# A change to a kernel

A Trainium2 kernel in raw Bass. Each change is traced through the code before it is run; then its result is given, and at the end why.

## The inputs

The reference program's inputs, by name, type and shape:

~~~text
L0_attn_x: float32 [16, 256, 128]
L0_attn_Wq: float32 [128, 128]
L0_attn_Wk: float32 [8, 128]
L0_attn_Wv: float32 [8, 128]
L0_ffn_sW1: float32 [1, 128, 512]
L0_ffn_sb1: float32 [1, 512]
L0_ffn_sW2: float32 [1, 512, 128]
L0_ffn_sb2: float32 [1, 128]
L0_ffn_rW1: float32 [15, 128, 256]
L0_ffn_rb1: float32 [15, 256]
L0_ffn_rW2: float32 [15, 256, 128]
L0_ffn_rb2: float32 [15, 128]
L0_ffn_gW: float32 [128, 15]
L0_ffn_gb: float32 [15]
L1_attn_Wq: float32 [128, 128]
L1_attn_bq: float32 [128]
L1_attn_Wk: float32 [128, 128]
L1_attn_bk: float32 [128]
L1_attn_Wv: float32 [128, 128]
L1_attn_bv: float32 [128]
L1_attn_Wo: float32 [128, 128]
L1_attn_bo: float32 [128]
L1_ffn_router_w: float32 [8, 128]
L1_ffn_gate_w: float32 [8, 512, 128]
L1_ffn_up_w: float32 [8, 512, 128]
L1_ffn_down_w: float32 [8, 128, 512]
~~~

## The kernel

This version passes the check below. Parts that the changes do not touch are left out, as marked.

~~~python
from contextlib import ExitStack
import numpy as np
import concourse.bass as bass
from concourse import mybir
F32 = mybir.dt.float32
F32R = mybir.dt.float32r
BF16 = mybir.dt.bfloat16
ALU = mybir.AluOpType
ACT = mybir.ActivationFunctionType
AX_X = mybir.AxisListType.X
P = 128
D = 128
# ... lines 13 to 33 left out
ROUNDS = 8
# ... lines 35 to 39 left out
def build(nc, A, out):
    GD = nc.dram_tensor("gates_t", (16, NTOK), F32, kind="Internal").ap()
    MD = nc.dram_tensor("masks_t", (NE1, NTOK), F32, kind="Internal").ap()
    with ExitStack() as ctx:
# ... lines 44 to 156 left out
        numbers = sorted(s.num for s in sems.values())
# ... lines 158 to 166 left out
        L0_PAIRS = 2 * ROUNDS
        def block(i, phase, cur=False, prev=None, nxt=None, tail=None):
            is_a, is_b, is_m = phase == "A", phase == "B", phase == "M"
            prev_is, nxt_is = prev is not None, nxt is not None
            tok0 = i * CH
            chunk = xT[:, bass.ds(tok0, CH)]
            has_tail = tail is not None
            own_tail = has_tail and is_a and not cur
            if is_a:
                def shares(n, of):
                    return [-(-n * (m + 1) // of) + (-n * m // of) for m in range(of)]
                n_steps = shares(TILES0, F_ROUNDS) + shares(L0_PAIRS, ROUNDS - F_ROUNDS)
                is_f = [r < F_ROUNDS for r in range(ROUNDS)]
            else:
                n_steps = [4] * ROUNDS
                is_f = [False] * ROUNDS
            n_rounds = 0 if phase == "E" else ROUNDS
            def steps_of(r):
                base = sum(n_steps[(F_ROUNDS if is_a and r >= F_ROUNDS else 0):r])
                return list(enumerate(range(base, base + n_steps[r])))
            order = [(1, -1)] if prev_is else []
            for r in range(n_rounds):
                if is_a and not is_f[r]:
                    for k, u in steps_of(r):
                        order += [(0, u - 1)] if u else []
                        order += [(1, r - 1)] if k == 1 and cur else []
                    if r == ROUNDS - 1:
                        order += [(0, L0_PAIRS - 1)]
                elif cur and r:
                    order += [(1, r - 1)]
            turn_order = [q for q in order if q[0] == 1]
            def odd_before(pair):
                return sum(1 for q in order[:order.index(pair)] if q[1] % 2 == 1)
            slots = []
            if is_a:
                for u in range(-LEAD, L0_PAIRS):
                    if u + LEAD < L0_PAIRS:
                        slots += [("M", 2 * (u + LEAD)), ("M", 2 * (u + LEAD) + 1)]
                    if u >= 0:
                        slots += [("X", 2 * u), ("X", 2 * u + 1)]
            placed = {}
            def place(r, names, steps=range(ROUNDS)):
                for k, name in zip(steps, names):
                    placed[r, k] = name
            of_prev = ("o1_0", "o1_1", "att1", "y1")
            of_cur = ("qk1_1", "qk1_2", "qk1_3", "v1")
            in_tail = ("o0_0", "o0_1", "o0_2", "o0_3", "ln", "logits", "masks")
            if is_a:
                at = {"q0_0": 15, "q0_1": 21, "q0_2": 23, "q0_3": 27, "k0": 29, "v0": 31}
                if cur:
                    at |= {"qk1_1": 3, "v1": 5, "qk1_2": 13, "qk1_3": 25}
                if prev_is:
                    at |= {"o1_0": 9, "o1_1": 10, "att1": 11, "y1": 12}
                if has_tail and cur:
                    at |= {"o0_0": 1, "o0_1": 2, "o0_2": 7, "o0_3": 8, "ln": 17, "logits": 18, "masks": 20}
                step_of_tile = {t: (r, k) for r in range(F_ROUNDS) for k, t in steps_of(r)}
                placed = {step_of_tile[t]: name for name, t in at.items()}
                if nxt_is and cur:
# ... lines 225 to 239 stand in the diff
                if own_tail:
                    uses += list(in_tail)
                uses += ["qkn"] if nxt_is else []
            else:
                if is_m:
                    uses += ["total"]
# ... lines 246 to 252 stand in the diff
            of_layer0 = [name for name in projections if name[:2] != "qk"]
            def parts_free(act, name):
                n = projections.index(name)
                if n:
                    before = projections[n - 1]
                    if before in of_layer1:
                        act.wait_ge(split1, 2 * of_layer1.index(before) + 2)
                    else:
                        act.wait_ge(split0, of_layer0.index(before) + 1)
            def bank_mine(pe, name):
                if uses.index(name):
                    pe.wait_ge(mi_free, uses.index(name))
            def bank_full(eng, name):
                eng.wait_ge(mi_full, uses.index(name) + 1)
            with nc.Block(no_gpsimd_drain=True) as blk:
                @blk.sync
                def _(sp):
                    if is_a:
                        for e in range(NE0):
                            if e >= 4:
                                sp.wait_ge(gated, 2 * (e - 4) + 2)
                            sp.dma_start(mqa.gate[:, e % 4, :],
                                         GD[e:e + 1, bass.ds(tok0, CH)].broadcast_to([P, CH])
                                         ).then_inc(gate_in[e % 4], 16)
                            if e == 3:
                                sp.dma_start(mqa.gt, GD[:, bass.ds(tok0, CH)]).then_inc(w_in, 16)
                    if is_b:
                        for e in range(NE1):
                            if e >= 2:
                                sp.wait_ge(masked, 2 * (e - 2) + 2)
                            sp.dma_start(moe.mask[e % 2],
                                         MD[e:e + 1, bass.ds(tok0, CH)].broadcast_to([P, CH])
                                         ).then_inc(gate_in[e % 2], 16)
                    if is_m:
                        sp.dma_start(moe.down[:, :, :], A["w_down"]).then_inc(w_in, 16)
                        for n in range(8):
                            if n >= 2:
                                sp.wait_ge(split, n - 1)
                            src = A["w_gate" if n < 4 else "w_up"][:, (n % 4) * 1024:(n % 4 + 1) * 1024]
                            sp.dma_start(moe.stage[:, n % 2, :], src).then_inc(stage_in[n % 2], 16)
                    if has_tail:
                        sp.wait_ge(mask_t, 1)
                        sp.dma_start(MD[:, bass.ds(tail * CH, CH)], mqa.mkT).then_inc(stored, 16)
                        sp.wait_ge(stored, 16)
                @blk.tensor
                def _(pe):
                    def up(t):
                        if t >= 2:
                            pe.wait_ge(act_done, t - 1)
                        if t == 0:
                            pe.wait_ge(split, 2)
                        f = slice(t * P, (t + 1) * P)
                        o = ps[:, B_H0 + t % 2, :]
# ... lines 306 to 344 left out
                    def scores1(n):
                        if cur:
                            pe.wait_ge(exp1_done, n)
                        if n % 2 == 0:
                            pe.wait_ge(split1, 2 * of_layer1.index(
                                "qkn" if n == ROUNDS else f"qk1_{n // 2}") + 2)
                        j, groups = pair_heads(n % ROUNDS)
# ... lines 352 to 376 left out
                    def head0(h):
                        n = h // 2
                        return pair_heads(n % ROUNDS)[1][h % 2], n // ROUNDS, (n % ROUNDS) // 2
# ... lines 380 to 401 left out
                    def turn(pair, b):
                        n = pair[1]
                        k = turn_order.index(pair)
                        if 2 * k + b:
                            pe.wait_ge(pts_ready, 2 * k + b)
                        if n >= 0:
                            pe.wait_ge(p_ready, n + 1)
                        for m, c in enumerate((0, P, 2 * P)):
                            last = nc.tensor.transpose(PT[:, m * P:(m + 1) * P],
                                                       e1[:, n % 2, b, c:c + P], ident[:, :])
                        last.then_inc(turned, 1)
                    def values(pair):
                        layer, n = pair
                        j, groups = pair_heads(n % ROUNDS)
                        if odd_before(pair):
                            pe.wait_ge(o_taken, odd_before(pair))
                        if layer == 1:
                            k = turn_order.index(pair)
                            pe.wait_ge(pts_ready, 2 * k + 2)
                            if n == 0:
                                pe.wait_ge(v1_ready, 1)
                        else:
                            if n == 0:
                                pe.wait_ge(v0_ready, 1)
                            pe.wait_ge(exp0_done, 2 * n + 2)
                        for kt in range(2):
                            for b, g in enumerate(groups):
                                o = OB[layer][32 * g:32 * g + 32, :]
                                if layer == 1:
                                    h = HG * g + j
                                    p = pts[:, k % 2, b, :]
                                    if kt == 0:
                                        last = nc.tensor.matmul(o, vx1[:, 0, h, :], p[:, 0:SEQ],
                                                                start=True, stop=True)
                                    else:
                                        last = nc.tensor.matmul(o[:, P:SEQ], vx1[:, 1, h, :], p[:, SEQ:W1C],
                                                                start=False, stop=True, skip_group_check=True)
                                else:
                                    last = nc.tensor.matmul(o, mqa.vx[:, n // ROUNDS, kt, :],
                                                            mqa.e[:, n % 2, b, kt * SEQ:(kt + 1) * SEQ],
                                                            start=(kt == 0), stop=(kt == 1))
                        last.then_inc(pv_done, 1)
# ... lines 444 to 447 left out
                    def shared(name):
                        bank_mine(pe, name)
                        if name[:2] == "qk":
                            if name == "qkn":
                                pe.wait_ge(xw1_ready, 1)
                            j = 0 if name == "qkn" else int(name[-1])
# ... lines 454 to 456 left out
                        elif name == "v1":
# ... lines 458 to 463 left out
                        elif name[:2] in ("q0", "k0"):
# ... lines 465 to 467 left out
                        elif name == "v0":
# ... lines 469 to 471 left out
                                                        start=True, stop=True)
                            last.then_inc(mi_full, 1)
                        elif name[:2] == "m_":
                            v = int(name[-1])
                            pe.wait_ge(row_max, 4 * v + 4)
                            for q in range(2):
                                last = nc.tensor.transpose(MI[:, q * P:(q + 1) * P], mqa.mx[:, v % 2, q, :],
                                                           ident[:, :])
                            last.then_inc(mi_full, 1)
                        elif name[:2] in ("o0", "o1"):
                            q = int(name[-1])
                            if name == "o1_0":
                                pe.wait_ge(o_taken, 1)
                            if name == "o0_0" and own_tail:
                                pe.wait_ge(o_taken, odd_before((0, L0_PAIRS - 1)) + 1)
                            ot = ot1 if name[1] == "1" else mqa.ot[:, q // 2]
                            q = q % 2
                            tiles_turned(lambda j: ot[:, j, q * P:(q + 1) * P])
                        elif name == "att1":
                            pe.wait_ge(att1_ready, 2)
                            for q in range(2):
                                last = nc.tensor.transpose(MI[:, q * P:(q + 1) * P], att1[:, q, :],
                                                           ident[:, :])
                            last.then_inc(mi_full, 1)
                        elif name == "y1":
                            for q in range(2):
                                o = MI[:, q * P:(q + 1) * P]
                                nc.tensor.matmul(o, attT[:, q * P:(q + 1) * P], wo1[:, :], start=True,
                                                 stop=False)
                                last = nc.tensor.matmul(o, ones[0:1, :], rows[0:1, D:2 * D], start=False,
                                                        stop=True)
                            last.then_inc(mi_full, 1)
                        elif name == "ffn":
                            pe.wait_ge(acc_taken, 1)
                            fs = mqa.fs if is_a else moe.fs
                            tiles_turned(lambda t: fs[:, t * P:(t + 1) * P])
                        elif name == "ln":
                            pe.wait_ge(xn_ready, CT)
                            tiles_turned(lambda t: mqa.xn[:, t, :])
                        elif name == "logits":
                            for t in range(CT):
                                last = nc.tensor.matmul(MI[:, t * NE1:(t + 1) * NE1],
                                                        mqa.xtn[:, t * P:(t + 1) * P], rw1[:, :],
                                                        start=True, stop=True)
                            last.then_inc(mi_full, 1)
                        elif name == "masks":
                            pe.wait_ge(route, 1)
                            for t in range(CT):
                                last = nc.tensor.transpose(MI[0:NE1, t * P:(t + 1) * P],
                                                           mqa.mw[:, t, 0:NE1], ident[:, :])
                            last.then_inc(mi_full, 1)
                        elif name == "total":
                            pe.wait_ge(rsum_ready, 1)
                            nc.tensor.matmul(MI[:, 0:16], ones[:, :], moe.rsum[:, :], start=True, stop=True
# ... lines 526 to 532 stand in the diff
                        if is_f[r]:
                            for k, t in steps_of(r):
                                up(t)
                                if last_turned and k in (0, 2):
                                    turn(last_turned, k // 2)
                                while downs < (t - 1 if cur and k == 4 else t - 4):
                                    down(downs)
                                    downs += 1
                                if last_turned and k == 4:
                                    values(last_turned)
                                if cur and k == min(5, n_steps[r] - 1):
                                    scores1(r + 1)
                                if (r, k) in placed:
                                    shared(placed[r, k])
                        elif is_a:
                            if r == F_ROUNDS:
                                for t in range(downs, TILES0):
                                    down(t)
                                pe.wait_ge(w_in, 16)
                                nc.tensor.matmul(ACC, mqa.b2[:, :], mqa.gt, start=False, stop=True
                                                 ).then_inc(down_done, 1)
                                scores0(0)
                                shared("ffn")
                                scores0(1)
                                scores0(2)
                                shared("m_0")
                                scores0(3)
                            for k, u in steps_of(r):
                                if u + LEAD < L0_PAIRS:
                                    scores0(u + LEAD)
                                if u % 2 == 0 and u + 2 < L0_PAIRS:
                                    shared(f"m_{u // 2 + 1}")
                                scores0_turned(u)
                                if cur and k == 1:
                                    turn((1, r - 1), 0)
                                if u:
                                    values((0, u - 1))
                                if cur and k == 1:
                                    if r < ROUNDS - 1:
                                        scores1(r + 1)
                                    turn((1, r - 1), 1)
                                    values((1, r - 1))
                                if (r, k) in placed:
                                    shared(placed[r, k])
                            if r == ROUNDS - 1:
                                values((0, L0_PAIRS - 1))
                                if own_tail:
                                    for name in in_tail:
                                        shared(name)
                                    shared("qkn")
                                begin_next()
                        else:
# ... lines 585 to 598 stand in the diff
                                    shared(placed[r, k])
                                if is_m and (r, k) == (6, 0):
                                    shared("total")
                                if nxt_is and (r, k) == (ROUNDS - 1, 0):
# ... lines 603 to 608 stand in the diff
                    if phase == "E":
                        turn((1, -1), 0)
                        turn((1, -1), 1)
                        values((1, -1))
                        for name in uses:
                            shared(name)
                @blk.scalar
                def _(act):
                    def gelu(t):
                        act.wait_ge(up_done, t + 1)
                        if t >= 6:
                            act.wait_ge(down_done, t - 5)
                        nc.scalar.activation(mqa.hb[:, t % 6, :], ps[:, B_H0 + t % 2, :], ACT.Gelu,
                                             bias=mqa.b1[:, t:t + 1]).then_inc(act_done, 1)
                    def silu(t):
                        act.wait_ge(up_done, 2 * t + 1)
                        if t >= 2:
                            act.wait_ge(gated, t - 1)
                        nc.scalar.activation(moe.sg[:, t % 2, :], ps[:, B_H0, :], ACT.Silu
                                             ).then_inc(act_done, 1)
                    def exp1(n):
                        act.wait_ge(neg_max1, n + 1)
                        act.wait_ge(top_taken, 16 * n + 4)
                        if n >= 2:
                            act.wait_ge(turned, 2 * turn_order.index((1, n - 2)) + 2)
                        elif n == 1 and prev_is:
                            act.wait_ge(turned, 2)
                        for m, (b, c, w) in enumerate(tiles1):
                            last = nc.scalar.activation(e1[:, n % 2, b, c:c + w], S1[:, b, c:c + w], ACT.Exp,
                                                        bias=nm1[:, n % 2, m:m + 1], scale=SCALE)
                        last.then_inc(exp1_done, 1)
                    def exp0(u):
                        if u >= 2:
                            act.wait_ge(pv_done, order.index((0, u - 2)) + 1)
                        for h in (2 * u, 2 * u + 1):
                            act.wait_ge(scored0_t, h + 1)
                            nc.scalar.activation(mqa.e[:, u % 2, h % 2, :], ps[:, slots.index(("X", h)) % 3, :],
                                                 ACT.Exp, scale=SCALE).then_inc(exp0_done, 1)
                    def empty(pair, b):
                        k = turn_order.index(pair)
                        act.wait_ge(turned, 2 * k + b + 1)
                        if k >= 2:
                            act.wait_ge(pv_done, order.index(turn_order[k - 2]) + 1)
                        nc.scalar.activation(pts[:, k % 2, b, :], PT[:, 0:W1C], ACT.Copy
                                             ).then_inc(pts_ready, 1)
                    def output(pair):
                        layer, n = pair
                        if n % 2 == 0:
                            return
                        act.wait_ge(pv_done, order.index(pair) + 1)
                        j = (n % ROUNDS) // 2
                        if layer == 1 and n == 1 and prev_is:
                            act.wait_ge(mi_full, uses.index("o1_1") + 1)
                        dst = ot1[:, j, :] if layer == 1 else mqa.ot[:, n // ROUNDS, j, :]
# ... lines 663 to 681 left out
                    def tokens_next():
                        if is_a and has_tail:
# ... lines 684 to 686 left out
                    def shared(name):
                        if name == "qkn":
                            if cur:
                                act.wait_ge(scored1, ROUNDS - 1)
                            project(name, 0)
                        elif name[:3] == "qk1":
                            project(name, int(name[-1]))
                        elif name[:2] in ("q0", "k0"):
                            project(name)
                        elif name == "v1":
                            bank_full(act, name)
                            if prev_is:
# ... lines 699 to 704 left out
                        elif name == "v0":
# ... lines 706 to 711 left out
                        elif name == "att1":
                            bank_full(act, name)
                            nc.scalar.activation(attT[:, :], MI[:, 0:SEQ], ACT.Copy).then_inc(mi_free, 1)
                        elif name == "y1":
# ... lines 716 to 718 left out
                        elif name == "ffn":
                            bank_full(act, name)
                            dst = mqa.g0[:, :, :].rearrange("p t d -> p (t d)") if is_a else chunk
                            nc.scalar.activation(dst, MI, ACT.Silu).then_inc(mi_free, 1)
                        elif name == "ln":
# ... lines 724 to 728 left out
                        elif name == "masks":
# ... lines 730 to 740 left out
                    for r in range(n_rounds):
                        last_turned = ((1, r - 1) if cur and r else None) or (
                            (1, -1) if prev_is and r == 0 else None)
                        if is_f[r]:
                            for k, t in steps_of(r):
                                gelu(t)
                                if last_turned and k in (1, 2):
                                    empty(last_turned, k - 1)
                                if has_tail and cur and (r, k) == std_at:
                                    tail_std()
                                if cur and k == 2:
                                    exp1(r)
                                if has_tail and cur and (r, k) == exp_at:
                                    tail_exp()
                                if last_turned and k == min(5, n_steps[r] - 1):
                                    output(last_turned)
                                if (r, k) in placed:
                                    shared(placed[r, k])
                        elif is_a:
                            if r == F_ROUNDS:
                                act.wait_ge(split0, len(of_layer0))
                                for g in range(NG):
                                    e = max(e for e in range(NE0) if e % 4 == g)
                                    act.wait_ge(gated, 2 * e + 2)
                                    nc.scalar.activation(mqa.kg[g], mqa.k[:, :].bitcast(F32), ACT.Copy,
                                                         scale=group[:, g:g + 1]).then_inc(k_ready, 1)
                                shared("ffn")
                            for k, u in steps_of(r):
                                exp0(u)
                                if cur and k == 1:
                                    empty((1, r - 1), 0)
                                if u:
                                    output((0, u - 1))
                                if cur and k == 1:
                                    empty((1, r - 1), 1)
                                    output((1, r - 1))
                                if cur and k == 0:
                                    exp1(r)
                                if (r, k) in placed:
                                    tokens_next()
                                    shared(placed[r, k])
                            if r == ROUNDS - 1:
                                output((0, L0_PAIRS - 1))
                                if own_tail:
                                    tail_std()
                                    shared("ln")
                                    tail_exp()
                                    shared("masks")
                                    tokens_next()
                                    shared("qkn")
                        else:
                            if nxt_is and r == ROUNDS - 1:
                                tokens_next()
                            for k, t in steps_of(r):
                                if is_b:
                                    silu(t)
                                if has_tail and (r, k) == std_at:
                                    tail_std()
                                if cur and k == 1:
                                    exp1(r)
                                if has_tail and (r, k) == exp_at:
# ... lines 802 to 810 stand in the diff
                                if nxt_is and (r, k) == (ROUNDS - 1, 0):
                                    shared("qkn")
                            if is_m:
                                act.wait_ge(stage_in[r % 2], 16 * (r // 2 + 1))
                                dst = moe.ghi if r < 4 else moe.uhi
                                nc.scalar.activation(dst[:, (r % 4) * 1024:(r % 4 + 1) * 1024],
                                                     moe.stage[:, r % 2, :], ACT.Copy).then_inc(high_ready, 1)
                    if is_m:
                        act.wait_ge(w_in, 16)
                        act.wait_ge(mean_ready, 4)
                        for e in range(NE1):
                            w = moe.down[:, e * PER_E1:(e + 1) * PER_E1, :]
                            nc.scalar.activation(w, w, ACT.Copy, scale=moe.mean[:, e:e + 1])
                    if is_b:
                        shared("ffn")
                    if phase == "E":
                        empty((1, -1), 0)
                        empty((1, -1), 1)
                        output((1, -1))
                        for name in uses:
                            shared(name)
                @blk.vector
                def _(dve):
                    def gated_tile(t):
                        dve.wait_ge(act_done, t + 1)
                        dve.wait_ge(up_done, 2 * t + 2)
                        if t >= 2:
                            dve.wait_ge(down_done, t - 1)
                        nc.vector.tensor_tensor(moe.h[:, t % 2, :], moe.sg[:, t % 2, :], ps[:, B_H1, :],
                                                ALU.mult).then_inc(gated, 1)
                    def max0(u):
                        for h in (2 * u, 2 * u + 1):
                            dve.wait_ge(scored0, h + 1)
                            g = 2 * (u % 2) + h % 2
                            nc.vector.reduce_max(mqa.mx[:, u // 2 % 2, :, 32 * g + R_MAX],
                                                 ps[:, slots.index(("M", h)) % 3, :].rearrange(
                                                     "p (q k) -> p q k", k=SEQ), AX_X).then_inc(row_max, 1)
                    def take_off(v):
                        bank_full(dve, f"m_{v}")
                        s, j = v // HG, v % HG
                        q = mqa.q[:, j, s * SEQ:(s + 1) * SEQ]
                        nc.vector.scalar_tensor_tensor(out=q, in0=MI[:, 0:SEQ], scalar=parts[:, 3:4],
                                                       in1=q.bitcast(F32), op0=ALU.mult, op1=ALU.add
                                                       ).then_inc(max_off, 1)
                        dve.wait_ge(max_off, v + 1)
                        nc.vector.sem_inc(mi_free, 1)
                    def search(n, piece):
                        if not cur:
                            return
                        k = piece // 2
                        found = 16 * n + 4 * k
                        if piece == 0 and n:
                            dve.wait_ge(scored1, n)
                            if n >= 2:
# ... lines 865 to 879 left out
                        if piece == 7 and (is_a or n == ROUNDS - 1):
# ... lines 881 to 885 left out
                            if n < ROUNDS - 1:
# ... lines 887 to 979 left out
                    if is_a:
                        nc.vector.tensor_copy(mqa.xw[:, :], chunk).then_inc(xw0_ready, 1)
                    if is_a or is_b:
# ... lines 983 to 986 left out
                    for r in range(n_rounds):
                        if is_a and r == F_ROUNDS:
# ... lines 989 to 996 left out
                        steps = steps_of(r)
                        done = 0
                        for k, t in steps:
                            if is_a and not is_f[r] and t + LEAD < L0_PAIRS:
# ... lines 1001 to 1005 left out
                            if is_a and not is_f[r] and t % 2 == 0 and t + 2 < L0_PAIRS:
# ... lines 1007 to 1009 left out
                            if (r, k) in placed:
                                shared(placed[r, k])
                            if has_tail and not own_tail and (r, k) == std_at:
                                tail_norm()
                            if has_tail and not own_tail and (r, k) == (exp_at[0], exp_at[1] + 1):
                                tail_weights()
                        if own_tail and r == ROUNDS - 1:
# ... lines 1017 to 1028 left out
                            dve.wait_ge(mean_ready, 1)
                            nc.vector.sem_inc(mi_free, 1)
                            nc.vector.tensor_scalar(moe.cnt[:, :], moe.tot[:, 0:NE1], 1.0, None, ALU.max
                                                    ).then_inc(mean_ready, 1)
                            dve.wait_ge(mean_ready, 2)
                            nc.vector.reciprocal(moe.rcnt[:, :], moe.cnt[:, :]).then_inc(mean_ready, 1)
                            dve.wait_ge(mean_ready, 3)
                            nc.vector.tensor_tensor(moe.mean[:, :], moe.tot[:, NE1:2 * NE1], moe.rcnt[:, :],
                                                    ALU.mult).then_inc(mean_ready, 1)
                    if is_b:
                        dve.wait_ge(down_done, TILES1)
                        nc.vector.tensor_copy(moe.fs, ACC).then_inc(acc_taken, 1)
                    if phase == "E":
                        for name in uses:
                            shared(name)
                @blk.gpsimd
                def _(pool):
                    def gate(t):
                        e = (t - T_SH) // 2
                        pool.wait_ge(act_done, t + 1)
                        pool.wait_ge(gate_in[e % 4], 16 * (e // 4 + 1))
                        h = mqa.hb[:, t % 6, :]
                        nc.gpsimd.tensor_tensor(h, h, mqa.gate[:, e % 4, :], ALU.mult).then_inc(gated, 1)
                    def mask(e):
                        if e == 0:
                            pool.wait_ge(split, 2)
                        pool.wait_ge(gate_in[e % 2], 16 * (e // 2 + 1))
                        if e >= 2:
                            pool.wait_ge(up_done, 2 * PER_E1 * (e - 1))
                        for src, dst in ((xhi, moe.xmhi), (xlo, moe.xmlo)):
                            nc.gpsimd.tensor_tensor(dst[:, e % 2, :], src[:, :].bitcast(F32),
                                                    moe.mask[e % 2], ALU.mult).then_inc(masked, 1)
                    def select(n):
                        pool.wait_ge(top_taken, 16 * n + 16)
                        pool.wait_ge(exp1_done, n + 1)
                        nc.gpsimd.tensor_scalar(xr[:, n % 2], xr[:, n % 2], IS_TAKEN, None, ALU.is_lt
                                                ).then_inc(is_taken, 1)
                        pool.wait_ge(is_taken, n + 1)
                        nc.gpsimd.tensor_tensor(e1[:, n % 2], e1[:, n % 2], xr[:, n % 2], ALU.mult
                                                ).then_inc(p_ready, 1)
                    def split_parts(name):
                        pool.wait_ge(proj_ready, projections.index(name) + 1)
                        j = 0 if name == "qkn" else int(name[-1])
                        for m, dst in enumerate((q1, k1)):
                            c = slice(m * SEQ, (m + 1) * SEQ)
                            nc.gpsimd.tensor_tensor(dst[:, j, :], full[:, c], high[:, c].bitcast(F32), ALU.subtract
                                                    ).then_inc(split1, 1)
                    if is_b:
                        mask(0)
                    for r in range(n_rounds):
                        if is_a and is_f[r]:
                            for k, t in steps_of(r):
                                if (r, k) in placed and placed[r, k] in of_layer1:
# ... lines 1082 to 1091 stand in the diff
                            pool.wait_ge(high_ready, r + 1)
                            hi, lo = (moe.ghi, moe.glo) if r < 4 else (moe.uhi, moe.ulo)
                            c = slice((r % 4) * 1024, (r % 4 + 1) * 1024)
                            nc.gpsimd.tensor_tensor(lo[:, c], moe.stage[:, r % 2, :],
                                                    hi[:, c].bitcast(F32), ALU.subtract).then_inc(split, 1)
                        if not is_a and cur and r < ROUNDS - 1:
                            select(r)
                        if nxt_is and r == ROUNDS - 1:
                            split_parts("qkn")
        def s_tiles(seq0):
            return sall[:, :, :].rearrange("p t d -> p (t d)")[:, bass.ds(seq0, SEQ)
                                                               ].rearrange("p (q d) -> p q d", d=D)
        class Bufs:
            pass
        phase_a = ExitStack()
        mqa = Bufs()
        mqa.ot = sb("ot0", [P, 2, HG, SEQ])
        mqa.att = sb("att0", [P, CT, D])
        mqa.g0 = sb("g0", [P, CT, D])
        by_expert = sb("by_expert", [64, CH])
        mqa.gt = by_expert[0:16, :]
        mqa.mkT = by_expert[32:32 + NE1, :]
        mqa.xn = mqa.g0
        mqa.xtn = mqa.att[:, :, :].rearrange("p t d -> p (t d)")
        mqa.bs = sb("bs1", [P, CT, 6])
        mqa.mv = sb("mv1", [P, CT, 2])
        mqa.std = sb("std1", [P, CT])
        mqa.rstd = sb("rstd1", [P, CT])
        mqa.l8 = sb("l81", [P, CT, 8])
        mqa.lt = sb("lt1", [P, CT, NE1 + 6])
        mqa.dif = sb("dif1", [P, CT, NE1])
        mqa.ex = sb("ex1", [P, CT, NE1])
        mqa.ws = sb("ws1", [P, CT])
        mqa.rw = sb("rwt1", [P, CT])
        mqa.mw = sb("mw1", [P, CT, 16])
        mqa.lg = sb("lg1", [P, CT, NE1 + 6])
        mqa.rep = sb("rep1", [P, CT, 8])
        def sa(name, shape, dt=F32):
            return sb(name, shape, dt, phase_a)
        mqa.w1hi = sa("w1hi", [P, TILES0 * P], F32R)
        mqa.w1lo = sa("w1lo", [P, TILES0 * P], F32R)
        mqa.w2 = sa("w2", [P, TILES0, D])
        wk0 = sa("wk0", [P, P])
        wv0 = sa("wv0", [P, DH])
        mqa.b1 = sa("b1", [P, TILES0])
        mqa.b2 = sa("b2", [16, D])
        mqa.vx = sa("vx0", [P, 2, 2, 32])
        mqa.mx = sa("mx0", [P, 2, 2, P])
        prologue = ExitStack()
        def sp_(name, shape, dt=F32):
            return sb(name, shape, dt, prologue)
        raw = sp_("raw", [P, TILES0 * P])
        cst = sp_("cst", [P, P])
        gw0 = sp_("gw0", [P, NE0])
        gb0 = sp_("gb0", [1, NE0])
        bs = sp_("bs", [P, NT, 6])
        mv = sp_("mv", [P, NT, 2])
        std = sp_("std", [P, NT])
        rstd = sp_("rstd", [P, NT])
        xn = mqa.ot[:, 0, :, :].rearrange("p (n j) (t d) -> p n (j t) d", n=2, d=D)
        lg = sp_("lg", [P, NT, NE0 + 5])
        lt = sp_("lt", [P, NT, NE0 + 5])
        l8 = sp_("l8", [P, NT, 8])
        rep = sp_("rep", [P, NT, 8])
        dif = sp_("dif", [P, NT, NE0])
# ... lines 1157 to 1169 left out
        with nc.Block(no_gpsimd_drain=True) as blk:
            @blk.sync
            def _(sp):
# ... lines 1173 to 1182 left out
            def _(act):
# ... lines 1184 to 1206 left out
            def _(pool):
# ... lines 1208 to 1222 left out
            def _(dve):
# ... lines 1224 to 1271 left out
            def _(pe):
# ... lines 1273 to 1307 left out
        block(1, "A", cur=True, nxt=SEQ)
        clear_semaphores()
        with nc.Fori(2, NCH) as i:
            block(i, "A", cur=True, prev=i * SEQ - 2 * SEQ, nxt=i * SEQ, tail=i - 1)
# ... lines 1312 to 1324 left out
        with ExitStack() as mid:
            moe.stage = sb("stage", [P, 2, 1024], F32, mid)
            block(0, "M", cur=True, prev=(NCH - 2) * SEQ, nxt=NCH * SEQ, tail=NCH - 1)
# ... lines 1328 to 1334 left out
        with nc.Fori(0, NCH - 1) as i:
            block(i, "B", cur=True, prev=i * SEQ + (NCH - 1) * SEQ, nxt=i * SEQ + (NCH + 1) * SEQ)
            clear_semaphores()
        block(NCH - 1, "B", cur=True, prev=(NSEQ - 2) * SEQ)
# ... lines 1339 to 1343 left out
        with nc.Block(no_gpsimd_drain=True) as blk:
            @blk.vector
            def _(dve):
# ... lines 1347 to 1354 left out
            def _(sp):
# ... lines 1356 to 1414 left out
~~~

## The check

Each version is built for the chip and then run in the instruction-level simulator with its race detector on. The run must end, and the outputs must be finite and agree with the reference within bounds. A version can fail by a data race, a semaphore race, a deadlock, NaN or inf, wrong values, a read of memory that it has not written, or a refusal by the build. The simulator fills memory that was never written with NaN and refuses most reads of bytes that still belong to an earlier tile. The race detector takes semaphore waits and drains, with what follows from them, as order. Queue order serves between TensorE's matmuls and transposes, except in the row-tile case below; on another engine it does not order a compute instruction's write after an earlier compute instruction's read, whatever the distance. It also counts as data races, when nothing orders them, two engines on one PSUM bank and 32-partition quadrant, reads included; two matmuls from different row tiles of one tiling mode into one bank and quadrant; and two Pool instructions in which different Q7 cores both read or both write the same 16 partitions, the cores being counted from each operand's start partition. A wait on an engine's compute instruction covers its earlier compute instructions. Most reads of SBUF or PSUM bytes last written under another tensor's name are refused, padding included.

## Change 1, to the kernel above

~~~diff
--- before.py
+++ after.py
@@ -225,15 +225,17 @@
                     placed[[(ROUNDS - 1, k) for k, u in steps_of(ROUNDS - 1) if u == L0_PAIRS - 2][0]] = "qkn"
             elif not is_b or cur or prev_is:
                 if cur:
-                    place(0, of_cur)
+                    place(0, of_cur[:2], (1, 3))
+                    place(1, of_cur[3:], (1,))
+                    place(3, of_cur[2:3])
                 if prev_is:
-                    place(1, of_prev[:3], (1, 2, 3))
-                    place(2, of_prev[3:])
+                    place(1, of_prev[:2], (2, 3))
+                    place(2, of_prev[2:])
                 if has_tail:
-                    place(2, in_tail[0:3], (1, 2, 3))
-                    place(3, in_tail[3:4])
-                    place(3, in_tail[4:6], (2, 3))
-                    place(4, in_tail[6:7], (1,))
+                    place(2, in_tail[0:2], (2, 3))
+                    place(3, in_tail[2:4], (1, 2))
+                    place(4, in_tail[4:6], (2, 3))
+                    place(5, in_tail[6:7], (1,))
             uses = [placed[k] for k in sorted(placed) if placed[k] != "qkn"]
             if is_a:
                 uses += ["ffn"] + [f"m_{v}" for v in range(L0_PAIRS // 2)]
@@ -246,7 +248,7 @@
                 uses += ["qkn"] if nxt_is else []
                 if is_b:
                     uses += ["ffn"]
-            std_at, exp_at = ((2, 2), (3, 2)) if is_a else ((3, 1), (4, 1))
+            std_at, exp_at = ((2, 2), (3, 2)) if is_a else ((4, 1), (5, 1))
             outputs = [name for name in uses if name[:2] in ("o0", "o1")]
             projections = [name for name in uses if name[:2] in ("qk", "q0", "k0")]
             of_layer1 = [name for name in projections if name[:2] == "qk"]
@@ -526,7 +528,7 @@
                                              ).then_inc(mi_full, 1)
                     def begin_next():
                         scores1(ROUNDS)
-                    downs = 0
+                    downs, unmultiplied = 0, None
                     for r in range(n_rounds):
                         last_turned = ((1, r - 1) if cur and r else None) or (
                             (1, -1) if prev_is and r == 0 else None)
@@ -585,14 +587,16 @@
                             for k, t in steps_of(r):
                                 if is_b:
                                     gate1(t)
-                                if last_turned and k in (1, 2):
-                                    turn(last_turned, k - 1)
                                 if is_b:
                                     up1(t)
                                     if t:
                                         down1(t - 1)
-                                if last_turned and k == 3:
-                                    values(last_turned)
+                                if unmultiplied and k == 1:
+                                    values(unmultiplied)
+                                    unmultiplied = None
+                                if last_turned and k in (2, 3):
+                                    turn(last_turned, k - 2)
+                                    unmultiplied = last_turned if k == 3 else None
                                 if cur and k == 2 and r < ROUNDS - 1:
                                     scores1(r + 1)
                                 if (r, k) in placed:
@@ -603,6 +607,8 @@
                                     shared("qkn")
                                 if nxt_is and (r, k) == (ROUNDS - 1, 2):
                                     begin_next()
+                            if r == ROUNDS - 1 and unmultiplied:
+                                values(unmultiplied)
                     if is_b:
                         down1(TILES1 - 1)
                         shared("ffn")
@@ -802,9 +808,9 @@
                                     tail_exp()
                                 if last_turned and k in (2, 3):
                                     empty(last_turned, k - 2)
-                                if cur and k == 0 and r > 1:
+                                if cur and k == 1 and r > 1:
                                     output((1, r - 2))
-                                if prev_is and (r, k) == (1, 0):
+                                if prev_is and (r, k) == (1, 1):
                                     output((1, -1))
                                 if (r, k) in placed:
                                     shared(placed[r, k])
@@ -1082,10 +1088,10 @@
                                     split_parts(placed[r, k])
                                 if t >= T_SH:
                                     gate(t)
-                        elif r == 0 and cur:
-                            for name in of_layer1:
-                                if name != "qkn":
-                                    split_parts(name)
+                        elif not is_a:
+                            for k, _ in steps_of(r):
+                                if placed.get((r, k)) in of_layer1:
+                                    split_parts(placed[r, k])
                         if is_b and r + 1 < NE1:
                             mask(r + 1)
                         if is_m:
~~~

### Trace

1. Hunks in order.
   - Placement, non-A phases: the MI-bank uses move to new (round, step) keys.
   - `std_at, exp_at` become (4,1), (5,1) outside A.
   - PE: new Python variable `unmultiplied`.
   - PE steps: `turn` moves from k 1,2 to k 2,3. `values` moves from (r,3) to (r+1,1); the two touch PT, pts, OB[1] and pv_done.
   - PE, end of round 7: leftover `values`.
   - ACT: `output` moves from k 0 to k 1 (OB, ot1, o_taken).
   - Pool: `split_parts` is spread over rounds by `placed` (split1, q1, k1).

2. Placement by hand, with cur, prev and tail (phase M). `of_cur[:2]` gives (0,1) qk1_1 and (0,3) qk1_2. `of_cur[3:]` gives (1,1) v1. `of_cur[2:3]` gives (3,0) qk1_3. Prev gives (1,2) o1_0, (1,3) o1_1, (2,0) att1, (2,1) y1. Tail gives (2,2) o0_0, (2,3) o0_1, (3,1) o0_2, (3,2) o0_3, (4,2) ln, (4,3) logits, (5,1) masks. No key occurs twice, so no name is lost. `uses` is sorted from the same dictionary, so the indices in `bank_mine` and `bank_full` follow the new order. `total` at (6,0) still follows masks, and qkn comes last at (7,0).

3. Are projections ready for the scores? `scores1(r + 1)` is issued at (r,2). n=2 at (1,2) needs qk1_1 from (0,1). n=4 at (3,2) needs qk1_2 from (0,3). n=6 at (5,2) needs qk1_3 from (3,0). Each even n waits on `split1` at `2 * of_layer1.index(...) + 2`, that is 2, 4, 6. `of_layer1` keeps qk1_1, qk1_2, qk1_3, qkn, so these counts name the right splits.

4. Can Pool stall itself? In round 0 it splits qk1_1 and qk1_2, then runs `mask(1)` and `select(0)`. qk1_2 needs PE at (0,3). Before that PE needs, of Pool's work, only mask 0, and, for turn b=1, pts_ready 1 from ACT's `empty` at (0,2). `turn((1,-1), ...)` has n=-1 and skips p_ready. The ACT projection of qk1_2 waits split1 at 2, from Pool's preceding split. In round 3 Pool waits for qk1_3, which PE issues at (3,0), using only mask 3 from Pool's round 2. `mask(4)` and `select(3)` come later and are needed only in round 4. No cycle forms. At r=7 qkn is not in `placed`, so it is split once, by the old line.

5. The deferred values. With prev, `order` is (1,-1),(1,0)...(1,6), so k runs 0 to 7. Pair k is turned at (k,2),(k,3) and multiplied at (k+1,1). First trip: at (0,2) turn b=0 has no pts wait. At (0,3) b=1 waits pts_ready 1. ACT empties at (0,2) and (0,3). At (1,1) `values((1,-1))` waits pts_ready 2. It is met before ACT enters round 1.

6. Is pts overwritten before the later read? `empty` for k=2 at (2,2) waits pv_done `order.index(turn_order[0]) + 1` = 1, and values for k=0 ran at (1,1). For k=7, pv_done 6 comes from values at (6,1). The two slots `k % 2` are guarded and the wait is reachable.

7. PT is rewritten at (r,2) under pts_ready 2k, for k=1 pts_ready 2, which covers both empties. For e1, `exp1(1)` at (1,1) waits turned 2, issued at (0,3). `exp1(n)` waits turned 2(n-1)+2 = 2n, issued at (n-1,3). PE gets there without `exp1(n)`: `scores1(n)` at (n-1,2) waits exp1_done n, from `exp1(n-1)` at (n-1,1). Selected data comes from p_ready n+1, with `select(n)` one round before its turn.

8. vx1 was the sharpest suspicion: values of the previous sequence now run at (1,1), and so does v1. On PE the block `if unmultiplied and k == 1` stands before `shared(placed[r, k])`, so `values((1,-1))` is issued first. The ACT writes to vx1 come after the `if prev_is:`, whose wait lines are left out; any wait on pv_done 1 is reachable, since nothing before that values needs v1. `values((1,0))` at (2,1) waits v1_ready, from (1,1). No one waits on its own successor.

9. OB and o_taken. `values((1,0))` has odd_before = 1. ACT's `output((1,-1))` runs at (1,1), waiting pv_done 1. PE's o1_0 at (1,2) also waits o_taken 1. ACT reaches that output after silu(5), which needs PE's gate of t=5, issued before the values, and after `exp1(1)`, whose turned 2 is met. Middle: `output((1,1))` at (3,1) waits pv_done 3, from values at (3,1), the third in order. Its ot1 write also waits mi_full for o1_1, issued at (1,3). Had output stayed at k 0, ACT's `exp1` would have had to follow a value issued only at k 1; the hunk moves both. Last: `output((1,5))` at (7,1), o_taken 4, and `values((1,6))` needs odd_before 4 (-1,1,3,5). It matches.

10. The last pair. `unmultiplied` is set at (7,3) and flushed after the steps of round 7, waiting pts_ready 16 from ACT (7,3). `begin_next` at (7,2) goes before and waits exp1_done 8, from `exp1(7)` at (7,1). (1,6) has even n, so no output is lost. Phase E has no rounds and its own calls stay.

11. The tail in M. o0_3 is at (3,2), std at (4,1), ln at (4,2), logits at (4,3), exp at (5,1), masks at (5,1), weights on DVE at (5,2). PE waits `route` at (5,1) and ACT waits there for masks. Could DVE need either to go on? ACT has issued `exp1(5)`, `tail_exp()` and `output((1,3))` before `shared`, and that output's pv_done comes from PE's `values((1,3))`, also before masks. DVE's search of round 5 reads scores issued at (4,2), and `select(4)` needs high_ready 5, the end of ACT round 4. The printed lines leave DVE free to reach (5,2).

12. At (4,2) PE turns b=0, scores, then ln; ACT empties b=0 before `shared("ln")`; PE's b=1 at (4,3) can proceed. ACT's tail_std at (4,1) stands before `exp1(4)`, while its inputs come from o0_3 a round earlier.

13. `total` at (6,0) waits rsum_ready. If rsum were taken before `tail_weights` at (5,2), the last chunk's weights would be missed. The lines that form rsum are left out, so the round cannot be read. Total is placed after (5,2), so a sum in between remains possible.

14. ot1 and q1/k1: qk1_3 is written in round 3, and layer-1 scores of n=6,7 come from round 5. `full` and `high` reuse is held by `parts_free`. Names and operands are unchanged; nothing new is allocated.

15. Weighing: no printed line yields a fault. The riskiest access is the later read of pts by the deferred `values`, closed by `act.wait_ge(pv_done, order.index(turn_order[k - 2]) + 1)`. What remains open is the unseen rsum and vx1 lines. The forecast is a pass.

Verdict before the run: it passes the check (chance of passing: 82 in 100).

### Result

The version deadlocked.

~~~text
DeadlockException: Deadlock detected!
simulate(): machine quiescent with 20 timeline(s) still parked — deadlock:
  Core 0: ACT waits for PE, PE waits for PL, PL waits for ACT.
  The program has branches, so an instruction said to be still to come may never run.
  Core 0: ACT is stuck at I-6466 (EventSemaphore, just before kernel.py:658): turned (Sem132) is 15 and mu
~~~

## Trying a fix

ACT is stuck with `turned` at 15, just before the `pts` activation in `empty`; the message is cut there. In phase M with `prev`, pair (1,6) has k=7, so `empty(last_turned, 1)` at (7,3) needs 16. The change moved that turn on PE from (7,2) to (7,3), behind `begin_next()` at (7,2). `scores1(ROUNDS)` there waits `split1` 8, the qkn split on Pool. Pool first waits `high_ready` 8, which ACT gives only after its round 7 steps, `empty` included: the circle ACT, PE, Pool, ACT. A repair can free the qkn split from `high_ready` 8. Splitting first on Pool does this and keeps the new turns; moving `begin_next` would also shift it behind the last step's matmuls in phase B.

~~~diff
--- before.py
+++ after.py
@@ -1095,4 +1095,6 @@
                         if is_b and r + 1 < NE1:
                             mask(r + 1)
+                        if nxt_is and r == ROUNDS - 1:
+                            split_parts("qkn")
                         if is_m:
                             pool.wait_ge(high_ready, r + 1)
@@ -1103,6 +1105,4 @@
                         if not is_a and cur and r < ROUNDS - 1:
                             select(r)
-                        if nxt_is and r == ROUNDS - 1:
-                            split_parts("qkn")
         def s_tiles(seq0):
             return sall[:, :, :].rearrange("p t d -> p (t d)")[:, bass.ds(seq0, SEQ)
~~~

The qkn split now needs only ACT's projection at (7,0), so `begin_next`, the second turn, `empty` and `high_ready` 8 can follow in that order. ACT waits `scored1` 7 before projecting, which still guards the overwritten q1 and k1. In phases A and B the order on Pool stays the same, and SP waits only `split` up to 6. What remains is a fault hidden behind the deadlock: the unprinted `rsum` lines against `tail_weights` at (5,2), or the vx1 waits. Chance of passing: 77 in 100.

The patched version passed the check.

The run confirms the cure on the simulator; the patched version was not run on a chip. Moving the split frees it from `high_ready` 8, and no wait is added or dropped. It gives up no part of the change. In phase M, Pool's last weight subtraction now stands behind the qkn split. The forecast's doubt about the `rsum` and vx1 lines was a guess at left-out code; the check found no fault there.

## Why change 1 failed

The rule comes from the code: in-order queues whose semaphore waits form a cycle never move. In the passing kernel turn b=1 came at (7,2) before `begin_next()`, so ACT could finish the round and release Pool. Phase B has no `high_ready` wait. A chip would hang too; the hang page of the Trainium skill names unsatisfiable semaphore waits as a cause.

The trace in hindsight. Step 10 went wrong: "`begin_next` at (7,2) goes before and waits exp1_done 8". It named one of the two printed waits. `scores1` with n=8 is even, so it also waits on `split1` for "qkn". Step 3 had quoted that wait, but ran it only for n=2, 4 and 6, giving "2, 4, 6".

Step 4 asked whether Pool could stall, and worked rounds 0 and 3 as for phase B (masks). For round 7 it noted only that qkn is "split once, by the old line", without reading what precedes that line in M: `pool.wait_ge(high_ready, r + 1)`. Its "No cycle forms" was therefore false for phase M. Step 11 did cite `high_ready`, as "the end of ACT round 4", but did not carry it to round 7.

Step 10's "waiting pts_ready 16 from ACT (7,3)" took for granted an `empty` that never runs. Following that call's own wait would have shown the cycle in the printed code. So step 15's "no printed line yields a fault" was false as well, and the fault did not lie in the unseen rsum and vx1 lines that it left open. The recounted indices in steps 6, 7 and 9 hold.

To carry over. When a producer such as `turn` moves past another call in the same queue, list every wait of the call it now stands behind, in each phase and in the last round, and follow each to its engine, and on through the waits that engine must pass, to see whether the chain needs the moved increment. Here Pool did not wait on `turned` itself, but ACT, on which it waited, did.
